# A change to a kernel

A Trainium2 kernel in raw Bass for eight cores. Each change is traced through the code before it is run; then its result is given, and at the end why.

## The inputs

From the reference program:

~~~python
kernel_name = 'mk_cond_resid_d2_seqx_r4_aa43ab'
_drawn_inputs = setup_inputs
def setup_inputs(seed: int=0):
    np.random.seed(seed)
    _w = jnp.asarray
    def _rec_inputs():
        import jax
        import jax.numpy as jnp
        _rk = jax.random.key(seed)
        x = -0.000125 + 0.9999 * jax.random.normal(jax.random.fold_in(_rk, 1), (4, 512, 256), jnp.float32)
        _lenS = 512 - jax.random.randint(jax.random.fold_in(_rk, 7), (4,), 0, max(1, 512 // 4) + 1, jnp.int32)
        _lenS2 = 512 - jax.random.randint(jax.random.fold_in(_rk, 8), (4,), 0, max(1, 512 // 4) + 1, jnp.int32)
        cond_1024 = -0.00493535 + 1.00056 * jax.random.normal(jax.random.fold_in(_rk, 11), (4, 256), jnp.float32)
        return (x, cond_1024)
    x, cond_1024 = _rec_inputs()
    def _L0_cond_setup():
        import jax, jax.numpy as jnp
        import numpy as np
        N, T, D, H = (64, 128, 256, 256)
        key = jax.random.key(seed)
        k1, k2, k3, k4 = jax.random.split(key, 4)
        x = jax.random.normal(k1, (N, T, D), dtype=jnp.float32)
        h0 = jax.random.normal(k2, (N, H), dtype=jnp.float32)
        Wx = jax.random.normal(k3, (D, H), dtype=jnp.float32) / jnp.sqrt(jnp.float32(D))
        Wh = jax.random.normal(k4, (H, H), dtype=jnp.float32) / jnp.sqrt(jnp.float32(H))
        b = jnp.zeros((H,), dtype=jnp.float32)
        return {'x': x, 'h0': h0, 'Wx': Wx, 'Wh': Wh, 'b': b}
    _L0_cond_all = _L0_cond_setup()
    _L0_cond_in = {k: v for k, v in _L0_cond_all.items() if k in ('Wx', 'Wh', 'b')}
    del _L0_cond_all
    def _L1_cond_setup():
        import jax, jax.numpy as jnp
        import numpy as np
        LATENT = 256
        key = jax.random.key(seed)
        k1, k2, k3, k4 = jax.random.split(key, 4)
        B, T, D = (64, 128, LATENT)
        h_t = jax.random.normal(k1, (B, D), dtype=jnp.float32)
        z = jax.random.normal(k2, (B, T, D), dtype=jnp.float32)
        bound = 1.0 / np.sqrt(2 * D)
        W = jax.random.uniform(k3, (D, 2 * D), minval=-bound, maxval=bound, dtype=jnp.float32)
        b = jax.random.uniform(k4, (D,), minval=-bound, maxval=bound, dtype=jnp.float32)
        alpha = jnp.full((D,), 0.1, dtype=jnp.float32)
        return {'h_t': h_t, 'z': z, 'W': W, 'b': b, 'alpha': alpha}
    _L1_cond_all = _L1_cond_setup()
    _L1_cond_in = {k: v for k, v in _L1_cond_all.items() if k in ('W', 'b', 'alpha')}
    del _L1_cond_all
    return {'x': x, 'cond_1024': cond_1024, 'L0_cond_Wx': _L0_cond_in['Wx'], 'L0_cond_Wh': _L0_cond_in['Wh'], 'L0_cond_b': _L0_cond_in['b'], 'L1_cond_W': _L1_cond_in['W'], 'L1_cond_b': _L1_cond_in['b'], 'L1_cond_alpha': _L1_cond_in['alpha']}
def setup_inputs(seed=0):
    import zlib
    import numpy as np
    out = dict(_drawn_inputs(seed))
    spreads = {'L0_cond_b': (0.0, 0.1), 'L1_cond_alpha': (0.10000000149011612, 0.6)}
    factors = {'L1_cond_b': 22.538}
    for name, (base, spread) in spreads.items():
        noise = np.random.default_rng([zlib.crc32(name.encode()), seed]).standard_normal(out[name].shape)
        drawn = base * np.exp(spread * noise) if base else spread * noise
        out[name] = jnp.asarray(drawn.astype(out[name].dtype))
    for name, factor in factors.items():
        out[name] = (out[name] * factor).astype(out[name].dtype)
    return out
~~~

## The kernel

This version passes the check below. Lines that stand in the diff are not repeated here, as marked.

~~~python
import numpy as np
import concourse.bass as bass
from concourse import mybir
from contextlib import ExitStack
BATCH, TIME, D = 4, 512, 256
# ... lines 6 to 25 stand in the diff
    ACT = mybir.ActivationFunctionType
    ctx = ExitStack()
# ... lines 28 to 35 stand in the diff
        wh_sb = sb("wh_sb", [P, NC, D])
# ... lines 37 to 82 stand in the diff
        rest_loaded = sem("rest_loaded")
        w1z_loaded = sem("w1z_loaded")
        w1h_loaded = sem("w1h_loaded")
        idle_ready = sem("idle_ready")
        cleared = sem("cleared")
        begun = sem("begun")
        leak_made = sem("leak_made")
# ... lines 90 to 108 stand in the diff
        stored = sem("stored")
        checked = sem("checked")
        compared = sem("compared")
        counted = sem("counted")
        pe_told, act_told, sp_told = sem("pe_told"), sem("act_told"), sem("sp_told")
        sp_knows = sem("sp_knows")
        block = ctx.enter_context(nc.Block())
        def if_again(engine):
            return engine.If(engine.value_load(again[0:1, 0:1]) != 0)
        @block.sync
        def _(sp):
            def store(first):
                for begin, end in zip((0,) + STORE_ENDS, STORE_ENDS):
                    sp.wait_ge(out_added, first + end)
                    sp.dma_start(out[:, begin:end], out_cols[:, begin:end]).then_inc(stored, DMA_INC)
            sp.dma_start(wx_sb[:, :, :], wx).then_inc(x_loaded, DMA_INC)
# ... lines 125 to 133 stand in the diff
                sp.sem_inc(sp_knows, 1)
                store(STEPS)
                sp.wait_ge(stored, 2 * len(STORE_ENDS) * DMA_INC)
            sp.wait_ge(stored, len(STORE_ENDS) * DMA_INC)
        @block.gpsimd
# ... lines 139 to 241 stand in the diff
                        count_agreed()
                        pe.wait_ge(pe_told, 1)
                        pe.sem_inc(pe_told, -1)
                sweep(last=True)
# ... lines 246 to 390 stand in the diff
                    step = nc.vector.tensor_tensor(agreeing[:, part], apart[:, part], apart[:, part], ALU.mult)
                else:
                    step = nc.vector.tensor_scalar(apart[:, part], agreeing[:, part], AGREE * AGREE, 1.0, ALU.is_le, ALU.mult)
# ... lines 394 to 400 stand in the diff
                dve.sem_inc(counted, -1)
                nc.vector.tensor_scalar(again[:, :], count[0:1, 0:1], float(2 * D * (CHUNKS - 1)), 1.0, ALU.not_equal, ALU.mult).then_inc(checked, 1)
                dve.wait_ge(checked, 2 * COMPARING + 1)
# ... lines 404 to 460 stand in the diff
    out = nc.dram_tensor("out_dram", _SHAPES["x"], mybir.dt.float32, kind="ExternalOutput").ap()
    two_recurrences(nc, *ins, out)
    return nc
def kernel(x, cond_1024, L0_cond_Wx, L0_cond_Wh, L0_cond_b, L1_cond_W, L1_cond_b, L1_cond_alpha):
# ... lines 465 to 489 stand in the diff
~~~

## The check

Each version is built for the chip and then run in the instruction-level simulator with its race detector on. The run must end, and the outputs must be finite and agree with the reference within bounds. A version can fail by a data race, a semaphore race, a deadlock, NaN or inf, wrong values, a read of memory that it has not written, or a refusal by the build. The simulator fills memory that was never written with NaN and refuses most reads of bytes that still belong to an earlier tile.

## Change 1, to the kernel above

~~~diff
--- before.py
+++ after.py
@@ -6,20 +6,21 @@
 CORES = 8
 P = 128
 QUAD = 32
-NJ = P // QUAD
 NC = D // P
-FQ = D // NJ
-CHUNKS = QUAD
+CHUNKS = 64
 STEPS = TIME // CHUNKS
 LAG = 2
-SWEEPS = 4
+AHEAD = 3
+SWEEPS = 5
 AGREE = 2.0 ** -17
-FIRST = LAG + 2
-STORE_ENDS = 4, 8, 12, 15, 16
-RING = 4
+FIRST = AHEAD + 1
+STORE_ENDS = 2, 4, 6, 7, 8
 BANK = 512
 BURST = 7
 DMA_INC = 16
+WARM0 = AHEAD + LAG - 1
+def place(k):
+    return (k + AHEAD) % STEPS
 def two_recurrences(nc, x, wx, wh, w1h, w1z, vectors, out):
     fp32 = mybir.dt.float32
     ALU = mybir.AluOpType
@@ -28,8 +29,8 @@
     with ctx:
         def sb(name, shape, dtype=fp32):
             return ctx.enter_context(nc.sbuf_tensor(name, shape, dtype))
-        def pb(name):
-            return ctx.enter_context(nc.psum_tensor(name, [P, BANK], fp32))
+        def pb(name, banks=1):
+            return ctx.enter_context(nc.psum_tensor(name, [P, BANK] if banks == 1 else [P, banks, BANK], fp32))
         def sem(name):
             return ctx.enter_context(nc.semaphore(name))
         wx_sb = sb("wx_sb", [P, NC, D])
@@ -37,46 +38,48 @@
         w1h_sb = sb("w1h_sb", [P, NC, D])
         w1z_sb = sb("w1z_sb", [P, NC, D])
         x_cols = sb("x_cols", [P, STEPS, NC, CHUNKS])
-        vectors_sb = sb("vectors_sb", [P, 2 * FQ + 3 * NC])
-        bias0_rows = vectors_sb[:, 0:FQ]
-        bias1_rows = vectors_sb[:, FQ:2 * FQ]
-        bias0_cols, alpha_cols, cond_cols = (vectors_sb[:, 2 * FQ + i * NC:2 * FQ + (i + 1) * NC] for i in range(3))
+        vectors_sb = sb("vectors_sb", [P, 4 * NC])
+        bias0_cols, bias1_cols, alpha_cols, cond_cols = (vectors_sb[:, i * NC:(i + 1) * NC] for i in range(4))
         idle = sb("idle", [P, BANK], mybir.dt.bfloat16)
         warm = sb("warm", [P, 1])
         ones = sb("ones", [P, 1])
-        leak = sb("leak", [P, NC, CHUNKS])
-        xw_rows = sb("xw_rows", [P, STEPS, FQ])
+        leak = sb("leak", [P, NC])
+        leak_steps = sb("leak_steps", [P, NC])
+        xw = sb("xw", [P, STEPS, NC, CHUNKS])
         starts0 = sb("starts0", [P, NC, CHUNKS + 1])
         starts1 = sb("starts1", [P, NC, CHUNKS])
-        before0 = sb("before0", [P, NC, CHUNKS + 1])
+        before0 = sb("before0", [P, NC, CHUNKS])
         before1 = sb("before1", [P, NC, CHUNKS])
-        leak_steps = sb("leak_steps", [P, NC])
+        ends0 = sb("ends0", [P, NC, CHUNKS])
+        h0 = sb("h0", [P, STEPS - 1, NC, CHUNKS])
+        h1 = sb("h1", [P, STEPS, NC, CHUNKS])
+        z = sb("z", [P, STEPS, NC, CHUNKS])
+        gate = sb("gate", [P, NC, CHUNKS])
+        gated = sb("gated", [P, 2, NC, CHUNKS])
         squares = sb("squares", [P, 2, NC, CHUNKS])
         slopes = sb("slopes", [P, NC, CHUNKS])
         sloped = sb("sloped", [P, NC, CHUNKS])
         moves = sb("moves", [P, NC, CHUNKS])
-        h0 = sb("h0", [P, RING, NC, CHUNKS])
-        h1 = sb("h1", [P, STEPS, NC, CHUNKS])
-        zero_z = sb("zero_z", [P, STEPS, NC, CHUNKS, 2])
-        gate_leak = sb("gate_leak", [P, NC, CHUNKS, 2])
-        pre0 = sb("pre0", [P, FQ])
         out_cols = sb("out_cols", [P, STEPS, NC, CHUNKS])
         apart = sb("apart", [P, 2 * NC, CHUNKS - 1])
         agreeing = sb("agreeing", [P, 2 * NC, CHUNKS - 1])
         agreed = sb("agreed", [P, 1])
         again = sb("again", [1, 1], mybir.dt.int32)
         acc0 = pb("acc0")
-        acc1 = [pb(f"acc1_{i}") for i in range(2)]
-        pre1 = [pb(f"pre1_{c}") for c in range(NC)]
-        mixed = [pb(f"mixed_{c}") for c in range(NC)]
+        acc1 = [pb(f"acc1_{i}", NC) for i in range(2)]
+        mixed = pb("mixed", NC)
         xw_bank = pb("xw_bank")
         count = xw_bank
         def start0(k):
-            return starts0[:, :, 0:CHUNKS] if k == 0 else h0[:, (k - 1) % RING, :, :]
-        def end0(k):
-            return starts0[:, :, 1:CHUNKS + 1] if k == STEPS - 1 else h0[:, k % RING, :, :]
+            return starts0[:, :, 0:CHUNKS] if k == 0 else h0[:, k - 1, :, :]
+        def end0(k, last=False):
+            if k < STEPS - 1:
+                return h0[:, k, :, :]
+            return ends0[:, :, :] if last else starts0[:, :, 1:CHUNKS + 1]
         def start1(k):
-            return starts1[:, :, 0:CHUNKS] if k == 0 else h1[:, k - 1, :, :]
+            return starts1[:, :, :] if k == 0 else h1[:, k - 1, :, :]
+        def sum0(t):
+            return acc0[:, (t % 2) * D // 2:(t % 2 + 1) * D // 2]
         x_loaded = sem("x_loaded")
         vectors_loaded = sem("vectors_loaded")
         wh_loaded = sem("wh_loaded")
@@ -90,19 +93,15 @@
         x_multiplied = sem("x_multiplied")
         xw_ready = sem("xw_ready")
         seeded0 = sem("seeded0")
-        seeded1 = sem("seeded1")
         summed0 = sem("summed0")
         summed1 = sem("summed1")
-        turned0 = sem("turned0")
-        turned1 = sem("turned1")
         z_ready = sem("z_ready")
+        h0_known = sem("h0_known")
         h1_ready = sem("h1_ready")
-        h0_known = sem("h0_known")
-        h1_known = sem("h1_known")
-        leak_ready = sem("leak_ready")
+        h1_last = sem("h1_last")
         gate_ready = sem("gate_ready")
+        gated_ready = sem("gated_ready")
         mixed_ready = sem("mixed_ready")
-        h1_last = sem("h1_last")
         squared = sem("squared")
         slope_steps = sem("slope_steps")
         out_added = sem("out_added")
@@ -125,9 +124,9 @@
             sp.dma_start(x_cols[:, 0:FIRST], x[:, 0:FIRST]).then_inc(x_loaded, DMA_INC)
             sp.dma_start(vectors_sb[:, :], vectors).then_inc(vectors_loaded, DMA_INC)
             sp.dma_start(wh_sb[:, :, :], wh).then_inc(wh_loaded, DMA_INC)
+            sp.dma_start(x_cols[:, FIRST:STEPS], x[:, FIRST:STEPS]).then_inc(rest_loaded, DMA_INC)
             sp.dma_start(w1z_sb[:, :, :], w1z).then_inc(w1z_loaded, DMA_INC)
             sp.dma_start(w1h_sb[:, :, :], w1h).then_inc(w1h_loaded, DMA_INC)
-            sp.dma_start(x_cols[:, FIRST:STEPS], x[:, FIRST:STEPS]).then_inc(rest_loaded, DMA_INC)
             store(0)
             sp.wait_ge(sp_told, 1)
             with if_again(sp):
@@ -139,103 +138,95 @@
         def _(pool):
             pool.memset(idle[:, :], 0.0).then_inc(idle_ready, 1)
             pool.memset(ones[:, :], 1.0).then_inc(cleared, 1)
-            pool.memset(h1[:, STEPS - 1], 0.0).then_inc(cleared, 1)
-            pool.memset(squares[:, 0], 0.0).then_inc(squared, 1)
-            pool.memset(zero_z[:, :, :, :, :], 0.0).then_inc(cleared, 1)
         @block.tensor
         def _(pe):
-            def product(bank, cols, w, c, j, to=0, start=False):
-                return nc.tensor.matmul(bank[QUAD * j:QUAD * (j + 1), to:to + FQ], cols, w[:, c, FQ * j:FQ * (j + 1)],
-                                        start=start, stop=False, skip_group_check=True)
-            def multiply_x0():
-                for c in range(NC):
-                    for j in range(NJ):
-                        product(acc0, x_cols[:, 0, c, :], wx_sb, c, j, start=c == 0)
-            def multiply_x(bank, first, steps):
-                for i in range(steps):
+            def product(out, rows, w, c, o, start=False):
+                for j in range(P // QUAD):
+                    last = nc.tensor.matmul(out[QUAD * j:QUAD * (j + 1)], w[:, c, o * P + QUAD * j:o * P + QUAD * (j + 1)], rows,
+                                            start=start, stop=False, skip_group_check=True)
+                return last
+            def multiply_x(bank, k, steps):
+                for o in range(NC):
                     for c in range(NC):
-                        for j in range(NJ):
-                            last = product(bank, x_cols[:, (first + i) % STEPS, c, :], wx_sb, c, j, i * FQ, start=i == c == 0)
+                        last = product(bank[:, o * steps * CHUNKS:(o + 1) * steps * CHUNKS].rearrange("p (k r) -> p k r", r=CHUNKS),
+                                       x_cols[:, place(k):place(k) + steps, c, :], wx_sb, c, o, start=o == c == 0)
                 last.then_inc(x_multiplied, 1)
-            def multiply_z(u):
-                for c in range(NC):
-                    for j in range(NJ):
-                        product(acc1[u % 2], zero_z[:, u % STEPS, c, :, 1], w1z_sb, c, j)
             def recur0(t, seeds):
-                if seeds:
-                    pe.wait_ge(seeded0, seeds)
-                for c in range(NC):
-                    for j in range(NJ):
-                        last = product(acc0, start0(t % STEPS)[:, c, :], wh_sb, c, j)
+                pe.wait_ge(seeded0, seeds)
+                for o in range(NC):
+                    for c in range(NC):
+                        last = product(sum0(t)[:, o * CHUNKS:(o + 1) * CHUNKS], start0(t % STEPS)[:, c, :], wh_sb, c, o)
                 last.then_inc(summed0, 1)
+            def multiply_z(u, last=False):
+                for o in range(NC):
+                    for c in range(NC):
+                        done = product(acc1[u % 2][:, o, 0:CHUNKS], z[:, u % STEPS, c, :], w1z_sb, c, o)
+                if last:
+                    done.then_inc(summed1, NC)
             def recur1(u):
                 for c in range(NC):
                     pe.wait_ge(h1_ready, NC * u + c + 1)
-                    for j in range(NJ):
-                        last = product(acc1[u % 2], start1(u)[:, c, :], w1h_sb, c, j)
-                        if u == 0 and c == NC - 1 and j == 0:
-                            last.then_inc(h1_known, 1)
-                last.then_inc(summed1, 1)
-            def keep_clock(u, times):
-                for _ in range(times):
-                    nc.tensor.matmul(acc1[u % 2][:, FQ:BANK], idle[:, 0:P], idle[:, FQ:BANK], start=False, stop=False, skip_group_check=True)
-            def sweep(first=False, last=False):
+                    for o in range(NC):
+                        done = product(acc1[u % 2][:, o, 0:CHUNKS], start1(u)[:, c, :], w1h_sb, c, o)
+                        if c == NC - 1:
+                            done.then_inc(summed1, 1)
+            def sweep(last=False):
                 for j in range(STEPS):
                     recur1(j)
-                    if not last:
+                    if not last or j + LAG < STEPS:
                         recur0(j + LAG, j + 1)
-                    multiplying = first and j + FIRST <= STEPS
-                    if multiplying:
-                        if j == 0:
-                            pe.wait_ge(rest_loaded, DMA_INC)
-                        multiply_x(xw_bank, j + FIRST, 1)
-                    pe.wait_ge(seeded1, j + 1)
-                    if not multiplying:
-                        keep_clock(j + 1, 2 if last else 1)
-                    if not last:
+                    if not last or j + 1 < STEPS:
                         pe.wait_ge(z_ready, j + 1)
-                    multiply_z(j + 1)
-                if not last:
-                    keep_clock(STEPS, 3)
+                        multiply_z(j + 1)
                 pe.sem_inc(h1_ready, -NC * STEPS)
-                pe.sem_inc(seeded1, -STEPS)
-                if not last:
-                    pe.sem_inc(seeded0, -STEPS)
-                    pe.sem_inc(z_ready, -STEPS)
+                pe.sem_inc(seeded0, -(STEPS - LAG if last else STEPS))
+                pe.sem_inc(z_ready, -(STEPS - 1 if last else STEPS))
             def count_agreed():
                 pe.wait_ge(compared, 1)
                 pe.sem_inc(compared, -1)
                 nc.tensor.matmul(count[0:1, 0:1], agreed[:, :], ones[:, :], start=True, stop=True).then_inc(counted, 1)
-            def fill(banks, times):
-                for i in range(times):
-                    nc.tensor.matmul(banks[i % 2][:, :], idle[:, 0:P], idle[:, :], start=True, stop=True, skip_group_check=True)
+            def fill(bank):
+                nc.tensor.matmul(bank, idle[:, 0:P], idle[:, :], start=True, stop=True, skip_group_check=True)
             pe.wait_ge(idle_ready, 1)
-            fill(acc1, BURST)
+            fill(acc0[:, :])
+            for u in range(2):
+                for o in range(NC):
+                    fill(acc1[u][:, o, :])
+            for _ in range(BURST - 5):
+                fill(xw_bank[:, :])
             pe.wait_ge(x_loaded, 2 * DMA_INC)
-            multiply_x0()
+            multiply_x(xw_bank, STEPS - 3, 1)
+            multiply_x(mixed[:, 0, :], STEPS - 2, 2)
             pe.wait_ge(wh_loaded, DMA_INC)
-            pe.wait_ge(begun, 3 + NC)
-            recur0(0, 0)
-            fill(mixed, 2)
-            multiply_x(pre1[0], 1, 1)
-            multiply_x(pre1[1], 2, FIRST - 2)
-            recur0(1, 1)
-            pe.sem_inc(seeded0, -1)
+            recur0(-2, 1)
+            pe.wait_ge(rest_loaded, DMA_INC)
+            multiply_x(mixed[:, 1, :], 0, 2)
+            recur0(-1, 2)
+            pe.wait_ge(xw_ready, 2)
+            multiply_x(xw_bank, 2, 2)
+            pe.wait_ge(begun, 3)
+            recur0(0, 3)
             pe.wait_ge(w1z_loaded, DMA_INC)
-            pe.wait_ge(seeded1, 1)
-            pe.sem_inc(seeded1, -1)
             pe.wait_ge(z_ready, 1)
-            pe.sem_inc(z_ready, -1)
+            multiply_z(-1, last=True)
+            recur0(1, 4)
+            pe.wait_ge(xw_ready, 4)
+            multiply_x(xw_bank, 4, 1)
+            pe.sem_inc(seeded0, -WARM0)
+            pe.wait_ge(z_ready, 2)
             multiply_z(0)
+            pe.sem_inc(z_ready, -2)
             pe.wait_ge(w1h_loaded, DMA_INC)
-            sweep(first=True)
-            with pe.Fori(0, SWEEPS - 2):
+            with pe.Fori(0, SWEEPS - 1):
                 sweep()
             sweep(last=True)
             count_agreed()
             pe.wait_ge(pe_told, 1)
             pe.sem_inc(pe_told, -1)
             with if_again(pe):
+                pe.wait_ge(z_ready, 1)
+                multiply_z(0)
+                pe.sem_inc(z_ready, -1)
                 with pe.Fori(0, CHUNKS):
                     with if_again(pe):
                         sweep()
@@ -246,145 +237,125 @@
         @block.scalar
         def _(act):
             def seed0(t):
-                nc.scalar.activation(acc0[:, 0:FQ], xw_rows[:, (t - 1) % STEPS, :], ACT.Copy).then_inc(seeded0, 1)
-            def seed1(u):
-                nc.scalar.activation(acc1[u % 2][:, 0:FQ], bias1_rows, ACT.Copy).then_inc(seeded1, 1)
-            def step0(t, n, first=False):
-                act.wait_ge(turned0, n + 1)
-                tanh = nc.scalar.activation(end0(t % STEPS), pre0[:, :].rearrange("p (c r) -> p c r", c=NC), ACT.Tanh)
-                if first and t + 1 < STEPS:
-                    act.wait_ge(xw_ready, t + 1)
-                seed0(t + 1)
-                return tanh
-            def sweep(first=False, last=False):
+                nc.scalar.activation(sum0(t), xw[:, t % STEPS, :, :].rearrange("p c r -> p (c r)"), ACT.Copy).then_inc(seeded0, 1)
+            def step0(t, n, last=False):
+                act.wait_ge(summed0, n)
+                nc.scalar.activation(end0(t % STEPS, last), sum0(t).rearrange("p (c r) -> p c r", c=NC), ACT.Tanh).then_inc(h0_known, 1)
+            def open_gate(u, c, n):
+                act.wait_ge(summed1, NC * n + c + 1)
+                nc.scalar.activation(gate[:, c, :], acc1[u % 2][:, c, 0:CHUNKS], ACT.Sigmoid).then_inc(gate_ready, 1)
+            def sweep(n, m, first=False, last=False):
                 for j in range(STEPS):
                     for c in range(NC):
-                        act.wait_ge(turned1, NC * j + c + 1)
-                        nc.scalar.activation(gate_leak[:, c, :, 0], pre1[c][:, 0:CHUNKS], ACT.Sigmoid).then_inc(gate_ready, 1)
+                        open_gate(j, c, n + j)
                     if not last:
-                        nc.scalar.activation(squares[:, (j + 1) % 2], h1[:, (j - 1) % STEPS, :, :], ACT.Square).then_inc(squared, 1)
+                        if first and j == 0:
+                            square = nc.scalar.activation(squares[:, j % 2, :, 0:CHUNKS - 1], starts1[:, :, 1:CHUNKS], ACT.Square)
+                        else:
+                            square = nc.scalar.activation(squares[:, j % 2], h1[:, (j - 1) % STEPS, :, :], ACT.Square)
+                        square.then_inc(squared, 1)
                     for c in range(NC):
-                        act.wait_ge(mixed_ready, NC * j + c + 1)
-                        nc.scalar.activation(h1[:, j, c, :], mixed[c][:, 0:2 * CHUNKS].rearrange("p (r two) -> p r two", two=2)[:, :, 1], ACT.Tanh)\
+                        act.wait_ge(mixed_ready, NC * (n + j) + c + 1)
+                        nc.scalar.activation(h1[:, j, c, :], mixed[:, c, 0:CHUNKS], ACT.Tanh)\
                             .then_inc(h1_last if j == STEPS - 1 else h1_ready, 1)
-                    if last:
-                        after = nc.scalar.activation(warm[:, :], ones[:, :], ACT.Copy)
-                    else:
-                        after = step0(j + LAG, j, first)
-                    after.then_inc(h1_known, 1)
-                    seed1(j + 2)
-                act.sem_inc(turned1, -NC * STEPS)
-                act.sem_inc(mixed_ready, -NC * STEPS)
-                if not last:
-                    act.sem_inc(turned0, -STEPS)
+                    t = j + LAG
+                    if not last or t < STEPS:
+                        step0(t, m + j + 1, last)
+                    if not last or t + 1 < STEPS:
+                        if first and t + 1 == 4:
+                            act.wait_ge(xw_ready, 5)
+                        seed0(t + 1)
             act.wait_ge(cleared, 1)
             nc.scalar.activation(warm[:, :], ones[:, :], ACT.Sigmoid)
             act.wait_ge(vectors_loaded, DMA_INC)
-            act.wait_ge(turned0, 1)
+            act.wait_ge(x_multiplied, 1)
             for c in range(NC):
-                nc.scalar.activation(end0(0)[:, c, :], pre0[:, c * CHUNKS:(c + 1) * CHUNKS], ACT.Tanh, bias=bias0_cols[:, c:c + 1]).then_inc(h0_known, 1)
-            seed1(0)
+                tanh = nc.scalar.activation(h0[:, STEPS - AHEAD, c, :], xw_bank[:, c * CHUNKS:(c + 1) * CHUNKS], ACT.Tanh, bias=bias0_cols[:, c:c + 1])
+            tanh.then_inc(h0_known, 1)
             act.wait_ge(xw_ready, 1)
+            seed0(-2)
+            step0(-2, 1)
+            seed0(-1)
+            step0(-1, 2)
+            act.wait_ge(xw_ready, 3)
+            seed0(0)
+            step0(0, 3)
             seed0(1)
-            seed1(1)
-            step0(1, 1, first=True).then_inc(h1_known, 1)
-            act.sem_inc(turned0, -LAG)
-            sweep(first=True)
-            with act.Fori(0, SWEEPS - 2):
-                sweep()
-            sweep(last=True)
+            for c in range(NC):
+                open_gate(-1, c, 0)
+            for c in range(NC):
+                act.wait_ge(mixed_ready, c + 1)
+                nc.scalar.activation(starts1[:, c, 1:CHUNKS], mixed[:, c, 0:CHUNKS - 1], ACT.Tanh).then_inc(h1_ready, 1)
+            step0(1, 4)
+            act.wait_ge(xw_ready, 4)
+            seed0(2)
+            for s in range(SWEEPS):
+                sweep(1 + STEPS * s, WARM0 + STEPS * s, first=s == 0, last=s == SWEEPS - 1)
             act.wait_ge(act_told, 1)
             act.sem_inc(act_told, -1)
             with if_again(act):
+                act.sem_inc(summed1, -NC * (1 + STEPS * SWEEPS))
+                act.sem_inc(mixed_ready, -NC * (1 + STEPS * SWEEPS))
+                act.sem_inc(summed0, -(WARM0 + STEPS * SWEEPS - LAG))
+                nc.scalar.activation(warm[:, :], ones[:, :], ACT.Copy).then_inc(h0_known, 1)
+                seed0(LAG)
                 with act.Fori(0, CHUNKS):
                     with if_again(act):
-                        sweep()
+                        sweep(0, 0)
+                        act.sem_inc(summed1, -NC * STEPS)
+                        act.sem_inc(mixed_ready, -NC * STEPS)
+                        act.sem_inc(summed0, -STEPS)
                         act.wait_ge(act_told, 1)
                         act.sem_inc(act_told, -1)
-                sweep(last=True)
+                sweep(0, 0, last=True)
         @block.vector
         def _(dve):
             COMPARING = 3
-            def add_bias0(bank, first, steps, n):
-                dve.wait_ge(x_multiplied, n + 1)
-                nc.vector.tensor_tensor(xw_rows[:, first - 1:first - 1 + steps, :], bank[:, 0:steps * FQ].rearrange("p (k f) -> p k f", f=FQ),
-                                        bias0_rows.unsqueeze(1).broadcast_to([P, steps, FQ]), ALU.add).then_inc(xw_ready, 1)
-            def turn0(n):
-                dve.wait_ge(summed0, n + 1)
-                nc.vector.transpose(pre0[:, :], acc0[:, 0:FQ]).then_inc(turned0, 1)
-            def add_z(t):
-                k = t % STEPS
-                nc.vector.tensor_tensor(zero_z[:, k, :, :, 1], x_cols[:, k, :, :], end0(k), ALU.add).then_inc(z_ready, 1)
+            def add_bias0(bank, k, steps, n):
+                dve.wait_ge(x_multiplied, n)
+                for o in range(NC):
+                    added = nc.vector.tensor_scalar(xw[:, k:k + steps, o, :],
+                                                    bank[:, o * steps * CHUNKS:(o + 1) * steps * CHUNKS].rearrange("p (k r) -> p k r", r=CHUNKS),
+                                                    bias0_cols[:, o:o + 1], None, ALU.add)
+                added.then_inc(xw_ready, 1)
+            def seed1(u):
+                nc.vector.tensor_copy(acc1[u % 2][:, :, 0:CHUNKS], bias1_cols.unsqueeze(2).broadcast_to([P, NC, CHUNKS]))
+            def add_z(u, known, last=False):
+                k = u % STEPS
+                dve.wait_ge(h0_known, known)
+                nc.vector.tensor_tensor(z[:, k, :, :], x_cols[:, place(k), :, :], end0(k, last), ALU.add).then_inc(z_ready, 1)
             def add_out(k):
-                nc.vector.tensor_tensor(out_cols[:, k, :, :], zero_z[:, k, :, :, 1], h1[:, k, :, :], ALU.add).then_inc(out_added, 1)
-            def add_slope(j):
-                dve.wait_ge(squared, j + 1)
+                nc.vector.tensor_tensor(out_cols[:, k, :, :], z[:, k, :, :], h1[:, k, :, :], ALU.add).then_inc(out_added, 1)
+            def mix(u, n, mixes):
+                for c in range(NC):
+                    dve.wait_ge(gate_ready, NC * n + c + 1)
+                    nc.vector.tensor_tensor(gated[:, u % 2, c, :], gate[:, c, :], z[:, u % STEPS, c, :], ALU.mult).then_inc(gated_ready, 1)
+                for c in range(NC):
+                    dve.wait_ge(gated_ready, NC * mixes + c + 1)
+                    nc.vector.scalar_tensor_tensor(mixed[:, c, 0:CHUNKS], start1(u)[:, c, :], leak[:, c:c + 1], gated[:, u % 2, c, :], ALU.mult, ALU.add)\
+                        .then_inc(mixed_ready, 1)
+            def add_slope(j, n):
+                dve.wait_ge(squared, n + j + 1)
                 so_far = leak_steps[:, :].unsqueeze(2).broadcast_to([P, NC, CHUNKS - 1]) if j == 0 else slopes[:, :, 1:CHUNKS]
                 step = nc.vector.scalar_tensor_tensor(slopes[:, :, 1:CHUNKS], squares[:, j % 2, :, 0:CHUNKS - 1], 1.0, so_far, ALU.subtract, ALU.mult)
                 if j == STEPS - 1:
                     step.then_inc(slope_steps, 1)
-            def slope_starts():
-                dve.wait_ge(slope_steps, 1)
+            def next_starts1(s):
+                done = s * (NC + 2)
+                dve.wait_ge(slope_steps, done + 1)
                 nc.vector.tensor_tensor(sloped[:, :, 1:CHUNKS], slopes[:, :, 1:CHUNKS], starts1[:, :, 0:CHUNKS - 1], ALU.mult).then_inc(slope_steps, 1)
-            def next_starts1():
+                dve.wait_ge(slope_steps, done + 2)
                 for c in range(NC):
-                    dve.wait_ge(h1_last, c + 1)
-                    if c == 0:
-                        dve.wait_ge(slope_steps, 2)
+                    dve.wait_ge(h1_last, s * NC + c + 1)
                     nc.vector.tensor_tensor(moves[:, c, 1:CHUNKS], h1[:, STEPS - 1, c, 0:CHUNKS - 1], sloped[:, c, 1:CHUNKS], ALU.subtract)\
                         .then_inc(slope_steps, 1)
                 for c in range(NC):
-                    dve.wait_ge(slope_steps, 3 + c)
+                    dve.wait_ge(slope_steps, done + 3 + c)
                     nc.vector.tensor_tensor_scan(starts1[:, c, :], slopes[:, c, :], moves[:, c, :], 0.0, ALU.mult, ALU.add).then_inc(h1_ready, 1)
-                dve.sem_inc(slope_steps, -(NC + 2))
-                dve.sem_inc(h1_last, -NC)
-            def sweep(first=False, last=False):
-                for j in range(STEPS):
-                    dve.wait_ge(h1_known, j + 2)
-                    nc.vector.tensor_tensor(gate_leak[:, :, :, 1], leak[:, :, :], start1(j), ALU.mult).then_inc(leak_ready, 1)
-                    dve.wait_ge(summed1, j + 1)
-                    for c in range(NC):
-                        nc.vector.transpose(pre1[c][:, 0:CHUNKS], acc1[j % 2][:, c * CHUNKS:(c + 1) * CHUNKS]).then_inc(turned1, 1)
-                    dve.wait_ge(leak_ready, j + 1)
-                    if not last:
-                        add_z(j + LAG - 1)
-                        if j == STEPS - 1:
-                            add_slope(j)
-                    elif j >= 1:
-                        add_out(j - 1)
-                    for c in range(NC):
-                        dve.wait_ge(gate_ready, NC * j + c + 1)
-                        nc.vector.tensor_tensor_scan(mixed[c][:, 0:2 * CHUNKS], zero_z[:, j, c, :, :].rearrange("p r two -> p (r two)"),
-                                                     gate_leak[:, c, :, :].rearrange("p r two -> p (r two)"), 0.0, ALU.mult, ALU.add)\
-                            .then_inc(mixed_ready, 1)
-                    if not last:
-                        if j == STEPS - 1:
-                            slope_starts()
-                        turn0(j)
-                        if first and j + FIRST <= STEPS:
-                            add_bias0(xw_bank, j + FIRST, 1, j + 2)
-                        if j < STEPS - 1:
-                            add_slope(j)
-                        if j == STEPS // 2:
-                            nc.vector.tensor_copy(before0[:, :, :], starts0[:, :, :])
-                            nc.vector.tensor_copy(before1[:, :, :], starts1[:, :, :])
-                    elif 2 <= j < 2 + COMPARING:
-                        compare_step(0, j - 2)
-                if not last:
-                    next_starts1()
-                dve.sem_inc(h1_known, -(STEPS + 1))
-                dve.sem_inc(summed1, -STEPS)
-                dve.sem_inc(leak_ready, -STEPS)
-                dve.sem_inc(gate_ready, -NC * STEPS)
-                if not last:
-                    dve.sem_inc(summed0, -STEPS)
-                    dve.sem_inc(squared, -STEPS)
-            def compare_step(layer, i, started=None, ended=None):
+            def compare_step(layer, i, n, started=None, ended=None):
                 part = slice(layer * NC, (layer + 1) * NC)
-                if layer == 0:
-                    started, ended = before0[:, :, 1:CHUNKS], starts0[:, :, 1:CHUNKS]
-                if i:
-                    dve.wait_ge(checked, layer * COMPARING + i)
+                if n:
+                    dve.wait_ge(checked, n)
                 if i == 0:
                     step = nc.vector.tensor_tensor(apart[:, part], started, ended, ALU.subtract)
                 elif i == 1:
@@ -394,7 +365,7 @@
                 step.then_inc(checked, 1)
             def compare(started1, ended1):
                 for i in range(COMPARING):
-                    compare_step(1, i, started1, ended1)
+                    compare_step(1, i, COMPARING + i, started1, ended1)
                 dve.wait_ge(checked, 2 * COMPARING)
                 nc.vector.tensor_reduce(agreed[:, :], apart[:, :].rearrange("p c r -> p (c r)"), mybir.AxisListType.X, ALU.add).then_inc(compared, 1)
                 dve.wait_ge(counted, 1)
@@ -404,57 +375,83 @@
                 dve.sem_inc(checked, -(2 * COMPARING + 1))
                 dve.sem_inc(pe_told, 1)
                 dve.sem_inc(act_told, 1)
-            dve.memset(starts0[:, :, :], 0.0).then_inc(begun, 1)
-            dve.memset(starts1[:, :, :], 0.0).then_inc(begun, 1)
-            dve.memset(slopes[:, :, :], 0.0).then_inc(begun, 1)
+            def sweep(n, m, s, last=False, keep=False):
+                for j in range(STEPS):
+                    if not last or j + 1 < STEPS:
+                        seed1(j + 1)
+                        add_z(j + 1, m + j + 1, last)
+                    mix(j, n + j, s * STEPS + j)
+                    if not last:
+                        add_slope(j, s * STEPS)
+                        if keep and j == STEPS // 2:
+                            nc.vector.tensor_copy(before0[:, :, :], starts0[:, :, 0:CHUNKS])
+                            nc.vector.tensor_copy(before1[:, :, :], starts1[:, :, :])
+                    elif j >= 1:
+                        add_out(j - 1)
+                    if last and not keep and j >= STEPS - LAG:
+                        for i in range(COMPARING) if j == STEPS - 1 else ():
+                            compare_step(0, i, i, starts0[:, :, 1:CHUNKS], ends0[:, :, 0:CHUNKS - 1])
+                if not last:
+                    next_starts1(s)
+            dve.memset(slopes[:, :, :], 0.0).then_inc(leak_made, 1)
             dve.wait_ge(vectors_loaded, DMA_INC)
-            dve.wait_ge(begun, 3)
+            for starts in starts0, starts1, moves:
+                nc.vector.tensor_copy(starts[:, :, 0], cond_cols).then_inc(begun, 1)
+            nc.vector.tensor_scalar(leak[:, :], alpha_cols, -1.0, 1.0, ALU.mult, ALU.add).then_inc(leak_made, 1)
+            dve.wait_ge(leak_made, 2)
+            nc.vector.tensor_scalar(leak_steps[:, :], leak[:, :], 0.0, 1.0, ALU.max, ALU.min).then_inc(leak_made, 1)
+            for power in range(STEPS.bit_length() - 1):
+                dve.wait_ge(leak_made, 3 + power)
+                nc.vector.tensor_tensor(leak_steps[:, :], leak_steps[:, :], leak_steps[:, :], ALU.mult).then_inc(leak_made, 1)
+            add_bias0(mixed[:, 0, :], STEPS - 2, 2, 2)
+            dve.wait_ge(h0_known, 1)
+            add_bias0(xw_bank, STEPS - 3, 1, 1)
+            add_bias0(mixed[:, 1, :], 0, 2, 3)
+            seed1(-1)
+            add_bias0(xw_bank, 2, 2, 4)
+            add_z(-1, 3)
+            seed1(0)
+            add_z(0, 4)
             for c in range(NC):
-                nc.vector.tensor_copy(starts0[:, c, 0:1], cond_cols[:, c:c + 1]).then_inc(begun, 1)
-                nc.vector.tensor_copy(moves[:, c, 0:1], cond_cols[:, c:c + 1])
-            for c in range(NC):
-                nc.vector.tensor_copy(starts1[:, c, 0:1], cond_cols[:, c:c + 1]).then_inc(h1_ready, 1)
-            for c in range(NC):
-                nc.vector.tensor_scalar(leak[:, c, :], alpha_cols[:, c:c + 1].to_broadcast([P, CHUNKS]), -1.0, 1.0, ALU.mult, ALU.add)\
-                    .then_inc(leak_made, 1)
-            dve.wait_ge(leak_made, NC)
-            nc.vector.tensor_scalar(leak_steps[:, :], leak[:, :, 0], 0.0, 1.0, ALU.max, ALU.min).then_inc(leak_made, 1)
-            for power in range(STEPS.bit_length() - 1):
-                dve.wait_ge(leak_made, NC + 1 + power)
-                nc.vector.tensor_tensor(leak_steps[:, :], leak_steps[:, :], leak_steps[:, :], ALU.mult).then_inc(leak_made, 1)
-            turn0(0)
-            dve.wait_ge(cleared, 3)
-            dve.wait_ge(h0_known, NC)
-            add_bias0(pre1[0], 1, 1, 0)
-            add_z(0)
-            add_bias0(pre1[1], 2, FIRST - 2, 1)
-            turn0(1)
-            dve.sem_inc(summed0, -LAG)
-            dve.wait_ge(leak_made, NC + STEPS.bit_length())
-            sweep(first=True)
-            with dve.Fori(0, SWEEPS - 2):
-                sweep()
-            sweep(last=True)
-            dve.wait_ge(h1_last, NC)
+                dve.wait_ge(gate_ready, c + 1)
+                nc.vector.tensor_tensor(mixed[:, c, 0:CHUNKS], gate[:, c, :], z[:, STEPS - 1, c, :], ALU.mult).then_inc(mixed_ready, 1)
+            add_bias0(xw_bank, 4, 1, 5)
+            dve.wait_ge(leak_made, 2 + STEPS.bit_length())
+            for s in range(SWEEPS):
+                sweep(1 + STEPS * s, WARM0 + STEPS * s, s, last=s == SWEEPS - 1)
+            dve.wait_ge(h1_last, NC * SWEEPS)
             add_out(STEPS - 1)
-            dve.sem_inc(h1_last, -NC)
             compare(starts1[:, :, 1:CHUNKS], h1[:, STEPS - 1, :, 0:CHUNKS - 1])
             dve.sem_inc(sp_told, 1)
             with if_again(dve):
                 dve.wait_ge(sp_knows, 1)
+                dve.sem_inc(gate_ready, -NC * (1 + STEPS * SWEEPS))
+                dve.sem_inc(gated_ready, -NC * STEPS * SWEEPS)
+                dve.sem_inc(h0_known, -(AHEAD + STEPS * SWEEPS))
+                dve.sem_inc(squared, -STEPS * (SWEEPS - 1))
+                dve.sem_inc(slope_steps, -(NC + 2) * (SWEEPS - 1))
+                dve.sem_inc(h1_last, -NC * SWEEPS)
                 nc.vector.memset(leak_steps[:, :], 0.0).then_inc(h1_ready, NC)
+                seed1(0)
+                nc.vector.tensor_copy(before0[:, :, :], starts0[:, :, 0:CHUNKS]).then_inc(z_ready, 1)
                 with dve.Fori(0, CHUNKS):
                     with if_again(dve):
-                        sweep()
+                        sweep(0, 0, 0, keep=True)
+                        dve.sem_inc(gate_ready, -NC * STEPS)
+                        dve.sem_inc(gated_ready, -NC * STEPS)
+                        dve.sem_inc(h0_known, -STEPS)
+                        dve.sem_inc(squared, -STEPS)
+                        dve.sem_inc(slope_steps, -(NC + 2))
+                        dve.sem_inc(h1_last, -NC)
                         for i in range(COMPARING):
-                            compare_step(0, i)
+                            compare_step(0, i, i, before0[:, :, 1:CHUNKS], starts0[:, :, 1:CHUNKS])
                         compare(before1[:, :, 1:CHUNKS], h1[:, STEPS - 1, :, 0:CHUNKS - 1])
                 dve.wait_ge(stored, len(STORE_ENDS) * DMA_INC)
-                sweep(last=True)
+                sweep(0, 0, 0, last=True, keep=True)
                 dve.wait_ge(h1_last, NC)
                 add_out(STEPS - 1)
 _SHAPES = {
-    "x": [P, STEPS, NC, CHUNKS], "wx": [P, NC, D], "wh": [P, NC, D], "w1h": [P, NC, D], "w1z": [P, NC, D], "vectors": [P, 2 * FQ + 3 * NC],
+    "x": [P, STEPS, NC, CHUNKS], "wx": [P, NC, D], "wh": [P, NC, D], "w1h": [P, NC, D], "w1z": [P, NC, D], "vectors": [P, 4 * NC],
 }
 def build_program(nc):
     ins = [nc.dram_tensor(f"{name}_dram", shape, mybir.dt.float32, kind="ExternalInput").ap() for name, shape in _SHAPES.items()]
@@ -465,25 +462,23 @@
     from concourse import bacc
     from concourse.bass_utils import run_bass_kernel_spmd
     def units(a):
-        return np.ascontiguousarray(np.moveaxis(np.asarray(a).reshape(NJ, NC, QUAD, -1), 1, 2).reshape(P, NC, -1))
-    def rows(b):
-        return np.repeat(np.asarray(b).reshape(NJ, FQ), QUAD, axis=0)
+        return np.ascontiguousarray(np.moveaxis(np.asarray(a).reshape(NC, P, -1), 0, 1))
     def cols(b):
         return units(b)[:, :, 0]
     w1 = np.asarray(L1_cond_W)
     shared = {
         "wx_dram": units(L0_cond_Wx), "wh_dram": units(L0_cond_Wh), "w1h_dram": units(w1[:, :D].T), "w1z_dram": units(w1[:, D:].T),
     }
-    vectors = [rows(L0_cond_b), rows(L1_cond_b), cols(L0_cond_b), cols(L1_cond_alpha)]
+    vectors = [cols(L0_cond_b), cols(L1_cond_b), cols(L1_cond_alpha)]
     xs, conds = np.asarray(x), np.asarray(cond_1024)
     maps = []
     for core in range(CORES):
         b = core % BATCH
-        chunks = xs[b].reshape(CHUNKS, STEPS, NJ, NC, QUAD)
+        chunks = np.roll(xs[b].reshape(CHUNKS, STEPS, NC, P), AHEAD, axis=1)
         maps.append(shared | {
-            "x_dram": np.ascontiguousarray(chunks.transpose(2, 4, 1, 3, 0).reshape(_SHAPES["x"])),
+            "x_dram": np.ascontiguousarray(chunks.transpose(3, 1, 2, 0)),
             "vectors_dram": np.concatenate(vectors + [cols(conds[b])], axis=1),
         })
     res = run_bass_kernel_spmd(build_program(bacc.Bacc("TRN2", target_bir_lowering=False, num_devices=1)), maps, core_ids=list(range(CORES)))
     got = np.stack([res.results[b]["out_dram"] for b in range(BATCH)])
-    return np.ascontiguousarray(got.reshape(BATCH, NJ, QUAD, STEPS, NC, CHUNKS).transpose(0, 5, 3, 1, 4, 2).reshape(BATCH, TIME, D))
+    return np.ascontiguousarray(got.reshape(BATCH, P, STEPS, NC, CHUNKS).transpose(0, 4, 2, 3, 1).reshape(BATCH, TIME, D))
~~~

### Trace

1. Hunks in order.
- Constants: CHUNKS 64, STEPS 8, AHEAD 3, SWEEPS 5, FIRST 4, WARM0 4, `place(k)`; NJ, FQ and RING go.
- `pb`: two-bank tensors.
- Buffers: new `xw`, `z`, `gate`, `gated`, `ends0`; `zero_z`, `gate_leak`, `pre0` and `pre1` go.
- Semaphores: `seeded1`, `turned0/1`, `h1_known`, `leak_ready` go; `gated_ready` comes.
- SP: the rest of x loads earlier.
- Pool: three memsets go.
- PE: weights become stationary; new warm-up and sweep.
- ACT and DVE: unrolled sweeps with absolute counts; retry path rewritten.
- Host: new packing.

2. PSUM. `acc0` 1, `acc1` 2×2, `mixed` 2, `xw_bank` 1: 8 banks of 8, all used. `seed1` writes [P,2,64] stepping 2 KiB; the Trainium skill's SBUF page measures VectorE PSUM accesses with such a step landing in the next bank of the same partition. Legal.

3. Host layout. `np.roll(..., AHEAD, axis=1)` puts step k in slot (k+3)%8. The first load, slots 0:4, holds k=5,6,7,0; the rest holds k=1..4. `multiply_x(xw_bank, 5, 1)` reads slot 0, `(mixed 0, 6, 2)` slots 1–2, both loaded. `(mixed 1, 0, 2)` reads slots 3–4, after `rest_loaded`; k=2,3 use 5–6 and k=4 uses 7. `units` gives W[c*128+p, n], so contraction c and output half o agree. The output transpose (0,4,2,3,1) restores batch, chunk, step, NC, P. `vectors` is bias0, bias1, alpha, cond, in the order unpacked.

4. Accumulate bits. `start=o == c == 0` clears each quadrant of the bank once; o=1 then finds clear bits and overwrites. For `acc0` and `acc1`, `fill` writes all 512 columns with `start=True` in five banks, so bits are set everywhere and later `start=False` products add onto the DVE or ACT seeds. Could a seed precede a fill? ACT waits `x_multiplied` 1 first and DVE waits `x_multiplied` 3 before `seed1(-1)`; PE matmuls complete in program order. Closed.

5. Warm-up by values. ACT: `x_multiplied` 1, tanh into h0[5], `h0_known` 1. DVE: `x_multiplied` 2 gives `xw_ready` 1 (k=6,7); `h0_known` 1 then k=5 gives 2; `x_multiplied` 3 gives 3 (k=0,1). ACT: seed0(-2) at `xw_ready` 1; PE `recur0(-2,1)` reads start0(6)=h0[5]; step0(-2) writes h0[6], `h0_known` 2; step0(-1) writes starts0[1:65], 3. PE needs `xw_ready` 2 to reuse `xw_bank`, which follows both the ACT and the DVE read. `begun` 3 covers column 0; `recur0(0,3)` leads to `h0_known` 4. `add_z(-1,3)` and `add_z(0,4)` match those counts. `multiply_z(-1, last=True)` gives `summed1` 2; `open_gate(-1,c,0)` waits 1 and 2. DVE fills `mixed`, ACT writes starts1[1:64], `h1_ready` 2. step0(1,4) gives `h0_known` 5; seed0(2) follows `xw_ready` 4. No wait needs a later item, so there is no cycle.

6. First sweep, n=1, m=4. j=0: PE waits `h1_ready` 1, 2; `summed1` becomes 4, and ACT waits 3, 4. `recur0(2,1)` waits `seeded0` 1, the seed0(2) left after −4. DVE `add_z(1,5)` has 5. `mix(0,1,0)` waits `gate_ready` 3, 4 and `gated_ready` 1, 2. ACT waits `mixed_ready` 3, 4. `step0(2,5)` waits `summed0` 5. At j=1 seed0(4) waits `xw_ready` 5, filled before the DVE sweep begins. j=7: `recur0(9,8)`, `add_z(8,12)`, with `h0_known` 12 from step0(8) at j=6. All counts meet.

7. Last sweep, s=4, n=33, m=36. PE runs recur0 for j=0..5, seeds needed 6; ACT leaves one and adds t+1=3..7, five: 6. `z_ready` takes 7 and drops 7. step0(7) at j=5 writes `ends0`; `add_z(7, 43, True)` at j=6 waits 43 = 1+4+32+6. `h1_last` reaches 10 = NC*SWEEPS. `out_added` reaches 8, the final store end.

8. Does an early increment spoil a decrement? PE does `sem_inc(z_ready, -2)` while DVE may already add for z[1]; the value can be 3, then 1. PE alone waits on it, the increments come from one engine in order, and the next wait is 1 for that very z[1]. The same arithmetic holds for `seeded0` −4 against seed0(2), and for −8 against the next sweep's seeds and z. For `h1_ready`, the ACT and DVE increments are ordered by `h1_last` and by recur1. No wait can take the wrong increment.

9. Bank conflicts. `acc0`: tanh reads sum0(t), then seed0(t+1) writes the other half, both on ACT; PE waits for that seed. ScalarE's queue is strict FIFO, as the Trainium skill's PSUM page states, so the seed's count covers the tanh and its h0. `acc1`: `seed1(j+1)` uses the other pair from recur1(j); its former reader open_gate(j-1) was awaited through `gate_ready` in mix(j-1). The c=0 sigmoid reads bank 0 while PE finishes bank 1. `mixed`: the c=0 and c=1 banks are separate, and mix(j) waits a gate issued after both tanhs of j-1.

10. First reads. The removed `h1[7]` and `squares` memsets: the first square reads starts1[1:64] and writes 0:63, and `add_slope` reads exactly 0:63. ACT reading its own starts1 follows `summed1` 4, which needed `h1_ready` 2. starts1 column 0 and moves column 0 come from the copies, slopes column 0 from the memset. `ones`: DVE lost its `cleared` wait, but ACT waits `cleared` and PE waits ACT's seeds before `count_agreed`. Closed.

11. Slopes. `leak_made` 6 = memset, leak, clip, three squarings; the sweep waits 2+4=6, giving leak to the eighth, and eight (square−1) factors keep the sign. `slope_steps` grows 1+1+2=4 a sweep, matching `done`. `squares[j%2]` is rewritten only after the mix that follows its reader. z is written in add_z and consumed after gates that themselves depended on `z_ready`, so the DVE read-after-write is fenced; `leak_made`, `gated_ready`, `checked` and `slope_steps` fence the others.

12. Values. Column r+1 of starts0 is the end of chunk r, compared with ends0 column r. Warm-up plus sweeps give about 40 steps of history for layer 0; a contracting tanh recurrence should agree within 2^-17, and layer 1 uses slope corrections. The target 2·256·63 matches 4·63 per partition. A miss enters the retry path: its subtractions, such as `summed0` 4+40−2=42 and `h0_known` 43, equal the totals reached.

13. Nothing found. The riskiest new access is DVE's `seed1(j+1)` into the `acc1` pair; `dve.wait_ge(gate_ready, NC * n + c + 1)` in the preceding mix closes it, and `z_ready` after it releases PE. The residual risk is convergence or a builder rule on two-bank PSUM tensors. The forecast is a pass.

Verdict before the run: it passes the check (chance of passing: 83 in 100).

### Result

The version passed the check. It also gave the right result on a Trainium2 chip.

## Why change 1 passed

A near version deadlocked:

~~~text
DeadlockException: Deadlock detected!
simulate(): machine quiescent with 64 timeline(s) still parked — deadlock:
  core 0 I-1960: parked on SemWait { wait: SyncWait { sync_type: semaphore, id: 121, ant_name: Some("mixed_ready"), wait_mode: sem_ge_imm, wait_value: Some(3), wait_reg: None }, receive_overhead_ns: 8 }
  core 0 I-2678: parked on SemWait { wait: SyncWait { sync_type: semaphore, id: 120, ant_name: Some("gated_ready"), wait_mode: sem_ge_imm, wait_value: Some(3), wait_reg: None }, receive_overhead_ns: 7 }
[cut]
~~~

From that version to this one:

~~~diff
--- before.py
+++ after.py
@@ -327,10 +327,10 @@
             def add_out(k):
                 nc.vector.tensor_tensor(out_cols[:, k, :, :], z[:, k, :, :], h1[:, k, :, :], ALU.add).then_inc(out_added, 1)
-            def mix(u, n):
+            def mix(u, n, mixes):
                 for c in range(NC):
                     dve.wait_ge(gate_ready, NC * n + c + 1)
                     nc.vector.tensor_tensor(gated[:, u % 2, c, :], gate[:, c, :], z[:, u % STEPS, c, :], ALU.mult).then_inc(gated_ready, 1)
                 for c in range(NC):
-                    dve.wait_ge(gated_ready, NC * n + c + 1)
+                    dve.wait_ge(gated_ready, NC * mixes + c + 1)
                     nc.vector.scalar_tensor_tensor(mixed[:, c, 0:CHUNKS], start1(u)[:, c, :], leak[:, c:c + 1], gated[:, u % 2, c, :], ALU.mult, ALU.add)\
                         .then_inc(mixed_ready, 1)
@@ -381,5 +381,5 @@
                         seed1(j + 1)
                         add_z(j + 1, m + j + 1, last)
-                    mix(j, n + j)
+                    mix(j, n + j, s * STEPS + j)
                     if not last:
                         add_slope(j, s * STEPS)
~~~

The easiest thing to break was the count inside `mix`. The warm-up mixes once without `gated`: it writes `gate * z` straight into `mixed` and, of the counts around `mix`, raises only `gate_ready` and `mixed_ready`. At the first sweep step (n=1), `gate_ready` and `mixed_ready` therefore carry two counts already, while `gated_ready` carries none.

The line that keeps this right is `dve.wait_ge(gated_ready, NC * mixes + c + 1)`, fed by `mix(j, n + j, s * STEPS + j)`. It waits for 1 and 2 at the first step.

The near version used `NC * n + c + 1`, which is 3, although the two products before it bring `gated_ready` only to 2. Its message shows this: I-2678 parked on `gated_ready` at 3, and I-1960 on `mixed_ready` at 3, the c=0 wait of ACT for a mix that never issues.

The rule comes from the code and the message: a wait value must be reachable from increments that do not themselves lie behind that wait. Over five sweeps the products number 80, equal to the retry path's `-NC * STEPS * SWEEPS`. Whether that path ran is not shown.

The trace in hindsight. The forecast was right. Step 6 decided it: "`gated_ready` 1, 2" beside "`gate_ready` 3, 4" is the offset that the near version got wrong. Steps 6 and 7 recount exactly: 12, 43, 6 seeds, `h1_last` 10. Step 12's 42, 43 and 4·63 per partition also hold.

Step 9 rests on an inference: the page says ScalarE's queue is strict FIFO, and completion in that order is read into it. Step 12 rested on a guess about convergence. The result settles one doubt of step 13, the build of two-bank PSUM tensors. It does not show whether the five sweeps agreed within `AGREE`, because a miss would enter the retry path, which could also have given right values; it shows nothing of whether that path ran.

To carry over. When a warm-up bypasses one stage of a pipeline whose waits use absolute counts, recount each semaphore separately from its own increments; a shared step index may fit its neighbours and be one round too high for the bypassed stage.
